# A change to a kernel

A Trainium2 kernel in raw Bass. Each change is traced through the code before it is run; then its result is given, and at the end why.

## The inputs

The reference program's inputs, by name, type and shape:

~~~text
x: float32 [4, 512, 256]
ctx_1024: float32 [4, 1601, 256]
L0_attn_Wq: float32 [256, 1024]
L0_attn_Wk: float32 [256, 1024]
L0_attn_Wv: float32 [256, 1024]
L0_attn_Wo: float32 [1024, 256]
L0_attn_bo: float32 [256]
L0_attn_rel_pos_bias: float32 [16, 256]
L0_xattn_Wq: float32 [256, 256]
L0_xattn_bq: float32 [256]
L0_xattn_Wkv: float32 [512, 256]
L0_xattn_bkv: float32 [512]
L0_xattn_q_gamma: float32 [16]
L0_xattn_k_gamma: float32 [16]
L0_ffn_classifier_weight: float32 [40, 256]
L0_ffn_e_score_correction_bias: float32 [40]
L0_ffn_gate_up_proj: float32 [40, 256, 256]
L0_ffn_down_proj: float32 [32, 256, 128]
~~~

## The kernel

This version passes the check below. Parts that the changes do not touch are left out, as marked.

~~~python
import math
from collections import namedtuple
from contextlib import ExitStack
import concourse.bass as bass
from concourse import mybir
F32 = mybir.dt.float32
F32R = mybir.dt.float32r
I32 = mybir.dt.int32
ALU = mybir.AluOpType
ACT = mybir.ActivationFunctionType
AX = mybir.AxisListType
P = 128
B, T, D = 4, 512, 256
KD = D // P
TT = T // P
# ... lines 16 to 23 left out
E_ROUTED, E_ALL, TOP_K, INTER = 32, 40, 6, 128
ROUTE_SCALE = 2.5
TILES = B * TT
# ... lines 27 to 52 left out
        last = dve.scalar_tensor_tensor(out=out, in0=tmp, scalar=1.5, in1=out,
                                        op0=ALU.add, op1=ALU.mult)
# ... lines 55 to 60 left out
        last = dve.bn_stats(stats[:, t, :], x[:, t, :])
    chain.then_wait(last)
    for t in range(tiles):
        last = dve.bn_aggr(mean_var[:, t, :], stats[:, t, :])
# ... lines 65 to 68 left out
        last = dve.tensor_scalar(out[:, t, :], x[:, t, :], mean_var[:, t, 0:1], rstd[:, t:t + 1],
                                 ALU.subtract, ALU.mult)
# ... lines 71 to 73 left out
def self_attention(nc, held, x, wq, wk, wv, wo, bo, bias_rev, ext_scratch, x1, rows, parts):
    STEPS = PAIRS * TT
    LAG_T = 2
    LAG_PV = 4
    SLOTS = 6
# ... lines 79 to 82 left out
    LOAD_X_AT = 15
# ... lines 84 to 89 left out
    LAST = STEPS * B + LOAD_X_AT + 1
# ... lines 91 to 104 left out
    for s in range(FIRST, LAST):
# ... lines 106 to 111 left out
    with ExitStack() as ctx:
# ... lines 113 to 118 left out
        ident = sb("ident", [P, P])
# ... lines 120 to 133 left out
        probs = sb("probs", [P, SLOTS, T])
# ... lines 135 to 205 left out
        def run_sync(sp, first_loads):
            sp.dma_start(xn[:], x[0].rearrange("(t p) d -> p t d", p=P)).then_inc(xn_in, 16)
            sp.dma_start(ext[:, P:P + BIAS_LEN], bias_rev).then_inc(bias_in, 16)
            for n, (r, w) in enumerate(zip(raw, (wq, wk, wv))):
# ... lines 210 to 226 left out
            for s in range(FIRST, LAST):
                b, i = divmod(s, STEPS)
                if 0 <= s < STEPS * B:
# ... lines 230 to 233 left out
                    if s < LANES * (1 + TILES):
                        lane, n = divmod(s, 1 + TILES)
                        sp.dma_start(parts[lane][n * P:(n + 1) * P, :], blank[:, 0:D]).then_inc(filled, 16)
# ... lines 237 to 256 left out
        def run_gpsimd(pool):
            pool.memset(ident[:], 0.0).then_inc(zeroed, 1)
            pool.wait_ge(zeroed, 1)
            pool.affine_select(out=ident[:], in_=ident[:], compare_op=ALU.not_equal, fill=1.0,
# ... lines 261 to 264 left out
            for s in range(STEPS * B):
                b, i = divmod(s, STEPS)
                for t in (2 * s, 2 * s + 1):
# ... lines 268 to 270 left out
                    pool.tensor_scalar(probs[:, t % SLOTS, 0:w], probs[:, t % SLOTS, 0:w],
# ... lines 272 to 276 left out
        def run_tensor(pe):
# ... lines 278 to 285 left out
            def fill(this):
# ... lines 287 to 290 left out
                if kind == "xt":
                    pe.wait_ge(xn_ready, b + 1)
                    for t in range(TT):
                        last = pe.transpose(pf[f % 2][:, t * P:(t + 1) * P],
                                            xn[:, t, i * P:(i + 1) * P], ident[:])
                elif kind in ("q", "k"):
                    which = "qk".index(kind)
# ... lines 298 to 318 left out
            def scores(s):
# ... lines 320 to 326 left out
                for n, (u, v) in enumerate(((q_hi, k_hi), (q_hi, k_lo), (q_lo, k_hi))):
# ... lines 328 to 333 left out
            def turn(t):
# ... lines 335 to 338 left out
                for k in range(r + 1):
                    last = pe.transpose(ptr[t % 2][:, k * P:(k + 1) * P],
                                        probs[:, t % SLOTS, k * P:(k + 1) * P], ident[:])
# ... lines 342 to 360 left out
            for s in range(FIRST, LAST):
# ... lines 362 to 370 left out
        def run_scalar(act):
# ... lines 372 to 389 left out
            def exps(t):
# ... lines 391 to 393 left out
                act.activation(probs[:, t % SLOTS, 0:w], probs[:, t % SLOTS, 0:w], ACT.Exp,
                               bias=neg_max[:, i:i + 1], scale=-1.0,
                               accum_out=sums[:, i:i + 1]).then_inc(exp_ready, 1)
            for n, (r, hi) in enumerate(zip(raw, w_hi)):
# ... lines 398 to 403 left out
            for s in range(FIRST + 1, LAST):
# ... lines 405 to 416 left out
        def run_vector(dve, first_halves, first_norm):
# ... lines 418 to 438 left out
            def biased(t):
# ... lines 440 to 443 left out
                if t >= SLOTS:
                    dve.wait_ge(pt_psum, t - SLOTS + 1)
                dve.wait_ge(s_psum, t + 1)
                dve.tensor_tensor_reduce(out=probs[:, t % SLOTS, 0:w], in0=ps[t % SCORES][:, 0:w],
# ... lines 448 to 484 left out
            for n, (r, hi, lo) in enumerate(zip(raw, w_hi, w_lo)):
# ... lines 486 to 492 left out
            for s in range(FIRST + 1, LAST):
# ... lines 494 to 532 left out
def cross_attention(nc, held, finished, psum_left, x1, ctx_t, wq_t, bq, wkv_t, bkv, q_gamma, k_gamma, x2, cls_t, score_bias, rows,
                    picked, sent):
    SAFE = 40.0
    ROWS = 2 * XD
    QUADS = H // 4
    KT = -(-M_KEYS // P)
    GROUPS = [(0, 4), (4, 8), (8, 12), (12, KT)]
    KB_OF = [0, 1, 0, 2]
    SLOTS = QUADS * KT
# ... lines 542 to 544 left out
    Q_RING = 6
    SPAN = 402
    SPAN_AT = [0, 400, 800, M_KEYS - SPAN]
    PLAN = [("kv", 0), ("kv", 1), ("kv", 2), ("kv", 3), ("o", 0), ("x", 0), ("x", 1), ("kv", 4),
            ("q", 0), ("q", 1), ("kv", 5), None, ("kv", 6), ("kt", 0), ("kt", 1), ("kv", 7),
            ("kt", 2), ("o", 0), ("kv", 8), ("kt", 3), ("kv", 9), ("kv", 10), ("kv", 11), ("kv", 12),
            ("qt", 0), ("qt", 1), ("qt", 2), ("qt", 3), ("kt", 4), ("kt", 5), ("o", 0), ("kt", 6),
            ("kt", 7), ("kt", 8), ("kt", 9), ("kt", 10), ("kt", 11), ("kt", 12), ("qt", 4), ("qt", 5),
            ("qt", 6), ("qt", 7), None, ("o", 0), None, None, None, None, None, None, None, None]
    RMS_AT = [4, 16, 23, 26]
    NORM_K_AT = [7, 8, 9, 10, 19, 20, 21, 22, 26, 27, 28, 29, 30]
    SPLIT_AFTER = 3
    CUTS = -(-KT // 2)
    CUT_AT = {4: 2, 6: 3, 12: 4, 17: 5, 21: 6}
    CUT_NEXT_AT = {31: 0, 33: 1}
    SQUARE_Q_AT = 10
    RMS_Q_AT = 11
    NORM_Q_AT = 14
    GAIN_Q_AT = 15
    CUT_Q_AT = [16, 29]
    LOAD_AT = {5: 4, 7: 5, 13: 6}
    LOAD_NEXT_AT = {18: 0, 22: 1, 32: 2, 34: 3}
    LOAD_X_AT = 15
    STORE_AT = 6
    NORM_X_AT = 44
    O_AT = 4
    PRO_BANKS = [6, 7, 0, 1, 2, 3, 4, 5]
    ROUTED = B - 1
    ROUTE = {(B - 2, 42): ("rx", 0, 0), (B - 2, 44): ("rx", 0, 1), (B - 2, 45): ("rl", 0, 0),
             (B - 2, 51): ("rk", 0, 0), (B - 1, 6): ("rx", 1, 0), (B - 1, 7): ("rx", 1, 1),
             (B - 1, 10): ("rl", 1, 0), (B - 1, 19): ("rk", 1, 0), (B - 1, 22): ("rx", 2, 0),
             (B - 1, 23): ("rx", 2, 1), (B - 1, 26): ("rl", 2, 0), (B - 1, 32): ("rk", 2, 0)}
    ROUTE_CONSTS_AT = (B - 2, 36)
    ROUTE_LOADS_AT = (B - 2, 30)
    ROUTE_LOAD_AT = {(B - 2, 30): 0, (B - 2, 32): 1, (B - 1, 16): 2}
    ROUTE_NORM_AT = {(B - 2, 38): 0, (B - 1, 1): 1, (B - 1, 17): 2}
    ROUTE_EXP_AT = {(B - 2, 48): 0, (B - 1, 12): 1, (B - 1, 28): 2}
# ... lines 582 to 587 stand in the diff
    FAR = 1.0e6
    def rows_of(c):
        return min(P, M_KEYS - c * P)
    def quad(j):
        b, r = divmod(j, SLOTS)
        return b, r // KT, r % KT, rows_of(r % KT)
    def slots_of(b):
        return range(O_AT + 1) if b == B else range(SLOTS)
    def step_of(b, s):
        if (b, s) in ROUTE:
            return ROUTE[b, s]
        step = PLAN[s]
        if step is None or step[0] == "o" and not (b >= 0 and b * SLOTS + s > KT):
            return None
        if step[0] != "o" and b + 1 >= B:
            return None
        return step
    fill_at, bank_at, left_by, holder = {}, {}, {}, {}
    act_out, dve_out, prepared, before = {}, {}, {}, {}
    n_act = n_dve = 0
    for b in range(-1, B + 1):
        for s in slots_of(b):
            group = (b * SLOTS + s - LAG_PV) // KT
            if group >= 0 and (b * SLOTS + s - LAG_PV) % KT == 0:
                left_by[group] = holder.get(6 + group % 2)
            if step_of(b, s) is None:
                continue
            kind = step_of(b, s)[0]
            f = len(fill_at)
            bank = PRO_BANKS[f % 8] if b < 0 else 7 - group % 2
            fill_at[b, s], bank_at[f], before[f] = f, bank, holder.get(bank)
            holder[bank] = f
            if kind in ("kt", "qt") or b < 0 and kind in ("x", "kv"):
                n_act += 1
            else:
                n_dve += 1
# ... lines 624 to 626 left out
    def fill_of(batch, kind, i):
        return fill_at[batch - 1, PLAN.index((kind, i))]
    with ExitStack() as ctx:
# ... lines 630 to 648 left out
        ident = sb("ident", [P, P])
# ... lines 650 to 656 left out
        place_i = sb("place_i", [P, ROUTED * TT, TOP_K], I32)
# ... lines 658 to 680 left out
        packed_area = k_area[:].rearrange("p n d -> p (n d)")[:, 0:ROUTED * TT * ROW]
# ... lines 682 to 696 left out
        at = ROUTED * TT * ROW
# ... lines 698 to 700 left out
        trash_at = piece(k_area[:], at + 160, ROUTED * TT * TOP_K).rearrange("p (t k) -> p t k", k=TOP_K)
# ... lines 702 to 707 left out
        banks = ctx.enter_context(nc.psum_tensor("xa_banks", [P, 8, 512], F32))
# ... lines 709 to 742 left out
        pv_done = sem("pv_done")
# ... lines 744 to 750 left out
        xr_in = [sem(f"xr_in{r}") for r in range(ROUTED)]
# ... lines 752 to 787 left out
        def run_sync(sp, first_weights):
# ... lines 789 to 792 left out
            for b in range(-1, B + 1):
                nb = b + 1
                for s in slots_of(b):
# ... lines 796 to 822 left out
                    if (b, s) == WEIGHTS_AT:
                        sp.wait_ge(pv_done, (B - 1) * SLOTS)
# ... lines 825 to 829 left out
        def run_gpsimd(pool, more_consts):
# ... lines 831 to 863 left out
                pool.tensor_tensor(k_tok[slot][0:m, :, XD:ROWS], heads,
                                   k_tok[slot][0:m, :, 0:XD].bitcast(F32), ALU.subtract
                                   ).then_inc(k_tok_ready, 1)
            def cut_q(batch, half):
                if half == 0:
                    pool.wait_ge(q_ready, batch + 1)
                else:
                    pool.wait_ge(prep_psum, fill_of(batch, "qt", 3) + 1)
                n = TT * H // 2
                twice = (q_heads[:, half * n:(half + 1) * n, :].unsqueeze(2)
                         .to_broadcast([P, n, 2, XD]))
                hi, lo = (q.rearrange("p t (h a d) -> p (t h) a d", a=2, d=XD)
                          for q in (q_hi, q_lo[:]))
                chain.then_wait(pool.tensor_copy(hi, twice))
                pool.tensor_tensor(lo, twice, hi.bitcast(F32), ALU.subtract
                                   ).then_inc(q_tok_ready, 1)
            def numbered(dst, pattern, base, channel):
                n = math.prod(count for _, count in pattern)
                chain.then_wait(pool.iota(numbers[:, 0:n], pattern=pattern, base=base,
                                          channel_multiplier=channel))
                made = numbers[:, 0:n]
                if len(pattern) == 2:
                    made = made.rearrange("p (a b) -> p a b", b=pattern[1][1])
                chain.then_wait(pool.tensor_copy(dst, made))
            def route_consts():
                pool.wait_ge(prep_psum, fill_of(B - 1, "kt", KT - 1) + 1)
                chain.then_wait(pool.memset(ones_f, 1.0))
                chain.then_wait(pool.tensor_copy(ones_r, ones_f))
                chain.then_wait(pool.affine_select(out=earlier_f, in_=ones_f, compare_op=ALU.is_gt, fill=0.0,
                                                   base=0, pattern=[[1, P]], channel_multiplier=-1))
                chain.then_wait(pool.tensor_copy(earlier_r, earlier_f))
                chain.then_wait(pool.memset(region_at[:, E_ROUTED:], FAR))
                numbered(region_at[:, 0:E_ROUTED], [[REGION, E_ROUTED]], 1, 0)
                numbered(trash_at, [[P * TOP_K, ROUTED * TT], [P, TOP_K]], TRASH, 1)
                numbered(meta[:, :, 2, :], [[1, ROUTED * TT], [0, TOP_K]], SPARE, TILES)
                pool.nop().then_inc(route_const, 1)
            def send(n):
# ... lines 901 to 906 stand in the diff
            pool.wait_ge(wkv_in, 16)
            chain.then_wait(pool.memset(ident[:], 0.0))
            chain.then_wait(pool.memset(xt[:, 0, 0:P], 0.0))
            pool.affine_select(out=ident[:], in_=ident[:], compare_op=ALU.not_equal, fill=1.0,
                               base=0, pattern=[[-1, P]], channel_multiplier=1
                               ).then_inc(const_ready, 1)
            pool.wait_ge(const_ready, 1)
            for j in range(4):
                chain.then_wait(pool.memset(xt[ROWS * j:ROWS * j + 1, 0, 0:P], 1.0))
            pool.tensor_copy(ones[:], xt[:, 0, 0:P]).then_inc(const_ready, 1)
            finished(pool)
            for v in v_one:
                last = pool.memset(v[:, :, :, XD:XD + 1], 1.0)
            last.then_inc(const_ready, 1)
            sends = 0
            for b in range(-1, B + 1):
                nb = b + 1
                for s in slots_of(b):
                    step = step_of(b, s)
                    if step is not None and step[0] == "o":
                        g = (b * SLOTS + s) // KT - 1
                        if g == QUADS * B - 1:
                            continue
                        if g % QUADS == 0:
                            pool.wait_ge(x_bv_ready, g // QUADS + 1)
                        wait_out(pool, fill_at[b, s])
                        cols = x_sb[:, :, (g % QUADS) * 4 * XD:(g % QUADS + 1) * 4 * XD]
                        pool.tensor_tensor(cols, cols, o_norm[:].rearrange("p t j d -> p t (j d)"),
                                           ALU.add).then_inc(x2_part, 1)
                    if 0 <= b < B and s == STORE_AT:
                        pool.wait_ge(x_in, 16 * (b + 1))
                        pool.tensor_tensor(x_sb[:], x_sb[:],
                                           bkv_row[:, D:2 * D].unsqueeze(1).to_broadcast([P, TT, D]),
                                           ALU.add).then_inc(x_bv_ready, 1)
                    if (b, s) == ROUTE_CONSTS_AT:
                        route_consts()
                    if (b, s) == MORE_CONSTS_AT:
                        more_consts(pool)
                    if b == B - 1 and s >= SEND_FROM:
                        while sends < min((s - SEND_FROM + 1) * SENDS_IN_16 // 16, ROUTED * TT * TOP_K):
                            send(sends)
                            sends += 1
                    if nb >= B:
                        continue
                    if nb >= 1 and step is not None and step[0] == "kv":
                        square_k(nb, step[1])
                    if s in NORM_K_AT:
                        norm_k(nb, NORM_K_AT.index(s))
                    if s in CUT_NEXT_AT and nb + 1 < B:
                        cut(nb + 1, CUT_NEXT_AT[s])
                    if nb == 0:
                        continue
                    if s + SPLIT_AFTER < SLOTS and (PLAN[s + SPLIT_AFTER] or ("", 0))[0] == "kt":
                        split_k(nb, PLAN[s + SPLIT_AFTER][1])
                    if s in CUT_AT:
                        cut(nb, CUT_AT[s])
                    if s == SQUARE_Q_AT:
                        wait_out(pool, fill_of(nb, "q", 1))
                        pool.tensor_tensor(xn[:].rearrange("p t (h d) -> p (t h) d", d=XD),
                                           q_heads, q_heads, ALU.mult).then_inc(q_sq_ready, 1)
                    if s in CUT_Q_AT:
                        cut_q(nb, CUT_Q_AT.index(s))
            while sends < ROUTED * TT * TOP_K:
                send(sends)
                sends += 1
        def run_tensor(pe):
            def keys_values(batch, c, bank):
                m, count, i = rows_of(c), CUTS * batch + c // 2, c % 2
                pe.wait_ge(ct_ready, count + 1)
                n = 0
                for k in range(KD):
                    for u, w in ((ct_hi, wkv_hi), (ct_hi, wkv_lo), (ct_lo, wkv_hi)):
                        last = pe.matmul(banks[0:m, bank, :], u[count % 2][:, k, i * P:i * P + m],
                                         w[:, k, :], start=(n == 0), stop=(n == 3 * KD - 1))
                        n += 1
                return last
            def turn_k(batch, c, bank):
                m = rows_of(c)
                pe.wait_ge(k_tok_ready, batch * KT + c + 1)
                for g in range(QUADS):
                    last = pe.transpose(banks[:, bank, g * P:g * P + m],
                                        k_tok[(batch * KT + c) % TURNED][0:m, 4 * g:4 * g + 4, :]
                                        .bitcast(F32).rearrange("p h d -> p (h d)"),
                                        ident[0:m, 0:m])
                return last
            def turn_x(batch, c, bank):
                pe.wait_ge(xn_ready, batch + 1)
                for t in range(TT):
                    last = pe.transpose(banks[:, bank, t * P:(t + 1) * P],
                                        xn[:, t, c * P:(c + 1) * P], ident[:])
# ... lines 997 to 1008 left out
            def turn_q(batch, n, bank):
                half, g, part = n // 4, n // 2 % 2, (q_hi, q_lo)[n % 2]
                pe.wait_ge(q_tok_ready, 2 * batch + half + 1)
                for t in range(TT):
                    last = pe.transpose(banks[:, bank, t * P:(t + 1) * P],
                                        part[:, t, g * P:(g + 1) * P].bitcast(F32), ident[:])
                return last
            def turn_heads(group, bank):
                for t in range(TT):
                    last = pe.transpose(banks[:, bank, t * P:(t + 1) * P],
                                        o_sb[:, t * P:(t + 1) * P], ident[:])
                return last
            def turn_row(r, c, bank):
                pe.wait_ge(xr_ready, r + 1)
                for t in range(TT):
                    last = pe.transpose(banks[:, bank, t * P:(t + 1) * P],
                                        packed[:, TT * r + t, c * P:(c + 1) * P], ident[:])
# ... lines 1026 to 1042 left out
            def prepare(b, s):
# ... lines 1044 to 1050 left out
                group = (b * SLOTS + s - LAG_PV) // KT
# ... lines 1052 to 1069 left out
                else:
                    last = turn_heads((b * SLOTS + s) // KT - 1, bank_at[f])
                last.then_inc(prep_psum, 1)
            def scores(j, shifted):
# ... lines 1074 to 1080 left out
                for k, q in enumerate(parts):
# ... lines 1082 to 1089 left out
            def times_v(j):
# ... lines 1091 to 1103 left out
                last.then_inc(pv_done, 1)
            def largest(b):
                if b >= 1:
                    pe.wait_ge(probs_ready, 2 * SLOTS * b)
# ... lines 1108 to 1121 left out
                for t in range(TT):
# ... lines 1123 to 1125 left out
                    for g in range(QUADS):
                        last = pe.transpose(banks[:, 4 + t % 2, g * P:(g + 1) * P],
                                            k_tok[t % 2][:, 4 * g:4 * g + 4, :]
                                            .bitcast(F32).rearrange("p h d -> p (h d)"), ident[:])
                    last.then_inc(shift_psum, 1)
                pe.wait_ge(shift_ready, TT * (b + 1))
            def run(b, shifted):
                for s in slots_of(b):
                    j = b * SLOTS + s
                    if 0 <= b < B:
                        scores(j, shifted)
                    if 0 <= j - LAG_PV < B * SLOTS:
# ... lines 1138 to 1156 left out
        def run_scalar(act):
# ... lines 1158 to 1188 left out
            def high_first(s):
# ... lines 1190 to 1198 left out
                if s + SPLIT_AFTER < SLOTS and (PLAN[s + SPLIT_AFTER] or ("", 0))[0] == "kt":
# ... lines 1200 to 1218 left out
                if s in CUT_Q_AT:
                    half, n = CUT_Q_AT.index(s), TT * H // 2
# ... lines 1221 to 1227 left out
            for b in range(-1, B):
                for s in slots_of(b):
# ... lines 1230 to 1233 left out
                    for n in range(2 * (b * SLOTS + s), 2 * (b * SLOTS + s) + 2) if b >= 0 else ():
                        _, _, _, m = quad(n // 2)
                        act.wait_ge(s_psum, n + 1)
                        if n >= RING:
                            act.wait_ge(pv_done, (n - RING) // 2 + 1)
# ... lines 1239 to 1266 left out
        def run_vector(dve):
# ... lines 1268 to 1278 left out
            def rms_part(part, squares, total, out, tmp, done):
                if part == 0:
# ... lines 1281 to 1283 left out
                elif part == 1:
# ... lines 1285 to 1290 left out
            def rms_k(batch, g, part):
                lo, hi = GROUPS[g]
                m, n = rows_of(lo), (hi - lo) * H
                if part == 0:
                    dve.wait_ge(sq_ready, batch * KT + hi)
                if part == 1 and batch >= 1:
                    dve.wait_ge(k_tok_ready, (batch - 1) * KT + hi)
                rms_part(part, sq[0:m, sq_at(lo):sq_at(lo) + hi - lo, :].rearrange("p t (h d) -> p (t h) d", h=H),
# ... lines 1299 to 1352 left out
            def pack(r, f, ranks):
# ... lines 1354 to 1356 left out
                if r == ROUTED - 1:
# ... lines 1358 to 1371 left out
            def evacuate(b, s):
# ... lines 1373 to 1422 left out
                else:
                    group = (b * SLOTS + s) // KT - 1
# ... lines 1425 to 1458 left out
            def low_first(s):
                if s + SPLIT_AFTER < SLOTS and (PLAN[s + SPLIT_AFTER] or ("", 0))[0] == "kt":
# ... lines 1461 to 1474 left out
                if s in CUT_Q_AT:
                    half, n = CUT_Q_AT.index(s), TT * H // 2
# ... lines 1477 to 1484 left out
            for b in range(-1, B + 1):
# ... lines 1486 to 1491 left out
                for s in slots_of(b):
# ... lines 1493 to 1495 left out
                    j = b * SLOTS + s - LAG_PV
                    if j >= 0 and j % KT == KT - 1:
                        group = j // KT
                        dve.wait_ge(pv_done, j + 1)
# ... lines 1500 to 1507 left out
                    for g, at in enumerate(RMS_AT):
# ... lines 1509 to 1522 left out
                                          ).then_inc(q_ready, 1)
                    if s == NORM_X_AT and nb + 1 < B:
                        normalise_x(nb + 1)
        def through(eng):
            eng.wait_ge(x2_part, QUADS * B)
        def stored(eng):
            eng.wait_ge(xr_out, 16 * ROUTED)
        def sent_ready(eng):
            eng.wait_ge(row_ready, ROUTED)
        return (Programs(run_sync, run_gpsimd, run_tensor, run_scalar, run_vector), first_loads, first_halves,
                first_norm, Kept(x_sb, cls, bias_row, router_in, through, stored, sent_ready))
def experts(nc, held, kept, sent, x2, gate_up_p, down_p, rows, parts, picked, out):
    SENTINELS = 2
    LAST = B - 1
    HUGE = 3.0e38
    FAR = 1.0e6
    TO_TILES = 1.5 * 2 ** 23 * P
    ZEROS = 16
    X_RING = 6
    T_RING = 3
    H_RING = 3
    W_RING = 3
    Y_RING = 16
    SCATTERS = 8
    SUM_LOADS = TILES // 2
    EARLY = 40
    AHEAD = 2
    SENT_BEFORE = LAST * TT * TOP_K
    ALONE = 12
    TOKENS_AT = {56: 0, 72: 1, 88: 2}
    FIRST_WEIGHTS = 22
    EARLY_STEPS = 24
    SKIPS = {"x": 4096, "to_send": 4608 + 288 + 14 * D * 4 - TILES * D * 4}
    CHUNK = 2
    CLOSED = 104
    LANE_OF = [t % LANES if t < CLOSED else 1 + (t - CLOSED) % (LANES - 1) for t in range(N_TILES)]
    BEFORE_IN_LANE = [max((n for n in range(t) if LANE_OF[n] == LANE_OF[t]), default=None) for t in range(N_TILES)]
    LAST_IN_FIRST = max(t for t in range(N_TILES) if LANE_OF[t] == 0)
    FIRST_LANE_AT = {112: 0, 115: 1, 118: 2, 121: 3}
    SUMS_PE = [1, 4]
    SUM_ORDER = [0, 2, 1, 3, 5, 4, 6, 7]
    with ExitStack() as ctx:
        def sb(name, shape, dt=F32):
            return ctx.enter_context(nc.sbuf_tensor("mo_" + name, shape, dt))
        def skip(name, n=None):
            sb("skip_" + name, [P, (SKIPS[name] if n is None else n) // 4])
        def sem(name):
            return held.enter_context(nc.semaphore("mo_" + name))
        scores = sb("scores", [P, TT, E_ALL])
        ident = sb("ident", [P, P])
        ones = sb("ones", [P, P])
        ones_r = sb("ones_r", [P, P], F32R)
        earlier = sb("earlier", [P, P])
        earlier_r = sb("earlier_r", [P, P], F32R)
        numbers = sb("numbers", [P, E_ROUTED * TILES], I32)
        region_at = sb("region_at", [P, E_ALL])
        trash_at = sb("trash_at", [P, TT, TOP_K])
        spare_no = sb("spare_no", [P, TT, TOP_K])
        tile_no = sb("tile_no", [P, 1])
        spare_at = sb("spare_at", [P, N_TILES])
        is_late = sb("is_late", [P, 1])
        late_rows = sb("late_rows", [P, 1])
        caps = sb("caps", [P, 2])
        first_row = sb("first_row", [P, 2])
        skip("end_consts", 2432)
        skip("x")
        packed = sb("packed", [P, TT, ROW])
        xt = sb("xt", [P, KD, T])
        same = sb("same", [P, TT, TOP_K, E_ALL])
        choice = sb("choice", [P, TT, E_ALL + SENTINELS])
        left = sb("left", [P, TT, E_ALL + SENTINELS])
        top = sb("top", [P, TT, 8])
        mask = sb("mask", [P, TT, E_ALL], F32R)
        counted = sb("counted", [P, TT, E_ALL], F32R)
        weights = sb("weights", [P, TT, E_ALL])
        place = sb("place", [P, TT, E_ALL])
        six = sb("six", [P, TT, 8])
        place_i = sb("place_i", [P, TT, TOP_K], I32)
        zero_w = sb("zero_w", [P, TT])
        stats = sb("stats", [P, TT, 6])
# ... lines 1603 to 1633 left out
        acc = sb("acc", [P, TT * LAST, D])
# ... lines 1635 to 1641 left out
        own_x = kept.x_sb
        banks = ctx.enter_context(nc.psum_tensor("mo_banks", [P, 8, 512], F32))
# ... lines 1644 to 1677 left out
        out_ready = sem("out_ready")
        sum_psum = sem("sum_psum")
        out_done = sem("out_done")
        meta = packed[:, :, D:].rearrange("p t (a k) -> p t a k", k=TOP_K)
        def tokens(c):
            t = CHUNK * c
            chunk = own_x[:, t - TT * LAST:t - TT * LAST + CHUNK, :] if t >= TT * LAST else acc[:, t:t + CHUNK, :]
            return chunk.rearrange("p t d -> p (t d)")
        def part(c, lane, n=1):
            at = (c * (LANES - 1) + lane - 1) * CHUNK * D
            return w_all[:, at:at + n * CHUNK * D]
# ... lines 1689 to 1696 left out
        def lane_rows(lane):
            return parts[lane][SPARE:, :].rearrange("(p t) d -> p (t d)", p=P)
        def tile_landed(eng, t):
            eng.wait_ge(y_sent[t % SCATTERS], 16 * (t // SCATTERS + 1))
        def run_sync(sp):
            kept.through(sp)
            load_weights(sp, FIRST_WEIGHTS, E_ROUTED)
            for i in range(2):
                at = i * E_ROUTED // 2 * D
                sp.dma_start(w_all[:, DOWN_AT + at:DOWN_AT + at + E_ROUTED // 2 * D],
                             down_p[:, at:at + E_ROUTED // 2 * D]).then_inc(w_in, 16)
            kept.stored(sp)
            sp.wait_ge(sent[0], 16 * SENT_BEFORE)
            sp.wait_ge(steer_ready, 1)
            for t in range(N_TILES):
                if t == EARLY:
                    sp.wait_ge(sent[1], 16 * TT * TOP_K)
                if t in TOKENS_AT:
                    b = TOKENS_AT[t]
                    sp.dma_start(acc[:, TT * b:TT * (b + 1), :], x2[b].rearrange("(t p) d -> p t d", p=P)
                                 ).then_inc(acc_in, 16)
                if t in FIRST_LANE_AT:
                    b = FIRST_LANE_AT[t]
                    if b == 0:
                        tile_landed(sp, LAST_IN_FIRST)
                    sp.dma_start(first_lane[:, TT * b:TT * (b + 1), :].rearrange("p t d -> p (t d)"),
                                 lane_rows(0)[:, TT * b * D:TT * (b + 1) * D]).then_inc(lane_in, 16)
                if t >= X_RING:
                    sp.wait_ge(t_psum, t - X_RING + 1)
                    sp.wait_ge(own_ready, t - X_RING + 1)
                at = sp.value_load(steer[0:1, t:t + 1], min_val=1, max_val=IDLE)
                sp.dma_start(xs[:, t % X_RING, :], rows[bass.ds(at, P), :]).then_inc(xs_in[t % X_RING], 16)
            for i in range(SCATTERS):
                sp.wait_ge(y_sent[i], 16 * (N_TILES // SCATTERS))
            for c in range(TILES // CHUNK):
                for lane in range(1, LANES):
                    sp.dma_start(part(c, lane), lane_rows(lane)[:, c * CHUNK * D:(c + 1) * CHUNK * D]
                                 ).then_inc(parts_in[c], 16)
            out_v = out.rearrange("b (t p) d -> p (b t) d", p=P)
            for b in range(B):
                sp.wait_ge(out_ready, 1 + max(SUM_ORDER.index(c) for c in range(TT * (b + 1) // CHUNK)))
                sp.dma_start(out_v[:, TT * b:TT * (b + 1), :],
                             own_x[:] if b == LAST else acc[:, TT * b:TT * (b + 1), :]).then_inc(out_done, 16)
            sp.wait_ge(out_done, 16 * B)
        def more_consts(pool):
            chain = Chain(pool, pool_chain)
            def numbered(dst, pattern, base, channel):
                n = math.prod(count for _, count in pattern)
                chain.then_wait(pool.iota(numbers[:, 0:n], pattern=pattern, base=base,
                                          channel_multiplier=channel))
                made = numbers[:, 0:n]
                if len(pattern) == 2:
                    made = made.rearrange("p (a b) -> p a b", b=pattern[1][1])
                chain.then_wait(pool.tensor_copy(dst, made))
            chain.then_wait(pool.memset(ident[:], 0.0))
            chain.then_wait(pool.affine_select(out=ident[:], in_=ident[:], compare_op=ALU.not_equal,
                                               fill=1.0, base=0, pattern=[[-1, P]], channel_multiplier=1))
            pool.memset(ones[:], 1.0).then_inc(const_ready, 1)
            pool.wait_ge(const_ready, 1)
            chain.then_wait(pool.tensor_copy(ones_r[:], ones[:]))
            chain.then_wait(pool.affine_select(out=earlier[:], in_=ones[:], compare_op=ALU.is_gt, fill=0.0,
                                               base=0, pattern=[[1, P]], channel_multiplier=-1))
            chain.then_wait(pool.tensor_copy(earlier_r[:], earlier[:]))
            chain.then_wait(pool.memset(region_at[:, E_ROUTED:], FAR))
            numbered(region_at[:, 0:E_ROUTED], [[REGION, E_ROUTED]], 1, 0)
            numbered(trash_at[:], [[P * TOP_K, TT], [P, TOP_K]], TRASH + TT * LAST * TOP_K * P, 1)
            numbered(spare_no[:], [[1, TT], [0, TOP_K]], SPARE + TT * LAST, TILES)
            numbered(tile_no[:], [[0, 1]], 0, 1)
            numbered(spare_at[:], [[0, N_TILES]], 0, 1)
            chain.then_wait(pool.tensor_scalar(is_late[:], tile_no[:], float(EARLY), None, ALU.is_ge))
            pool.tensor_scalar(late_rows[:], is_late[:], -float(P), None, ALU.mult)
            pool.memset(caps[:, 0:1], float(IDLE))
            pool.memset(caps[:, 1:2], float(E_ROUTED - 1))
            pool.memset(first_row[:, 1:2], 0.0)
            pool.nop().then_inc(const_ready, 1)
        def early_tiles(pool):
            chain = Chain(pool, early_ready)
            late = is_late[:].to_broadcast([P, E_ROUTED])
            pool.memset(choice[:, :, E_ALL:], HUGE)
            for i in range(3):
                pool.memset(early_n[i][:, 0:ZEROS], 0.0)
                last = pool.memset(all_n[i][:, 0:ZEROS], 0.0)
            chain.then_wait(last)
# ... lines 1780 to 1818 left out
        def run_gpsimd(pool):
# ... lines 1820 to 1823 left out
            for n in range(TT * TOP_K):
                t, k = divmod(n, TOP_K)
                pool.indirect_dma_start(
                    out=rows, out_offset=bass.IndirectOffsetOnAxis(ap=place_i[:, t, k:k + 1], axis=0),
                    in_=packed[:, t, :], in_offset=None).then_inc(sent[1], 16)
# ... lines 1829 to 1832 left out
        def run_tensor(pe):
            def keep_busy(n):
                for _ in range(n):
                    pe.matmul(banks[:, 3, 0:P], ident[:], ident[:], start=True, stop=True)
# ... lines 1837 to 1844 left out
            keep_busy(3)
            kept.through(pe)
            for c in range(KD):
                for t in range(TT):
                    last = pe.transpose(banks[:, c, t * P:(t + 1) * P], own_x[:, t, c * P:(c + 1) * P], ident[:])
                last.then_inc(xt_psum, 1)
            keep_busy(2)
# ... lines 1852 to 1857 left out
            keep_busy(20)
# ... lines 1859 to 1870 left out
            keep_busy(8)
# ... lines 1872 to 1874 left out
            keep_busy(16)
            pe.wait_ge(steer_ready, 1)
            pe.wait_ge(w_in, 16 * 5)
            def turn_rows(t):
                pe.wait_ge(xs_in[t % X_RING], 16 * (t // X_RING + 1))
                if t >= 2:
                    pe.wait_ge(t_out, t - 1)
                for c in range(KD):
                    last = pe.transpose(banks[:, t % 2, c * P:(c + 1) * P],
                                        xs[:, t % X_RING, c * P:(c + 1) * P], ident[:])
                last.then_inc(t_psum, 1)
            def front(t):
                pe.wait_ge(t_out, t + 1)
                pe.wait_ge(gu_ready, t + 1)
                if t >= 2:
                    pe.wait_ge(h_ready, t - 1)
                for half in range(2):
                    for c in range(KD):
                        at = c * 2 * INTER + half * INTER
                        last = pe.matmul(banks[:, 2 + t % 2, half * P:(half + 1) * P],
                                         gu[t % W_RING][:, at:at + INTER], xs_t[t % T_RING][:, c, :],
                                         start=(c == 0), stop=(c == KD - 1))
                last.then_inc(gu_psum, 1)
            def back(t, e):
                pe.wait_ge(h_ready, t + 1)
                if t >= 2:
                    pe.wait_ge(y_ready, t - 1)
                pe.matmul(banks[:, 4 + t % 2, 0:D], hidden_t[t % H_RING][:],
                          w_all[:, bass.ds(e * D + DOWN_AT, D)],
                          start=True, stop=True).then_inc(y_psum, 1)
            chosen = []
            for t in range(AHEAD):
                turn_rows(t)
            for t in range(N_TILES + 2):
                if t < N_TILES:
                    chosen.append(pe.value_load(steer[0:1, N_TILES + t:N_TILES + t + 1],
                                                min_val=0, max_val=E_ROUTED - 1))
                    if t + AHEAD < N_TILES:
                        turn_rows(t + AHEAD)
                    front(t)
                if t >= 2:
                    back(t - 2, chosen[t - 2])
            for n, c in enumerate(SUMS_PE):
                parts_landed(pe, c)
                if n >= 2:
                    pe.wait_ge(out_ready, SUM_ORDER.index(SUMS_PE[n - 2]) + 1)
                for lane in range(1, LANES):
                    last = pe.matmul(banks[:, n % 2, 0:CHUNK * D], ident[:], part(c, lane),
                                     start=(lane == 1), stop=(lane == LANES - 1))
                last.then_inc(sum_psum, 1)
        def run_scalar(act):
            act.wait_ge(early_psum, 1)
            act.activation(counts[:], banks[:, 2, 0:E_ROUTED], ACT.Copy).then_inc(early_out, 1)
            for c in range(KD):
                act.wait_ge(xt_psum, c + 1)
                act.activation(xt[:, c, :], banks[:, c, :], ACT.Copy).then_inc(xt_out, 1)
            act.wait_ge(shifted, 1)
            act.activation(scores[:], scores[:], ACT.Exp).then_inc(exp_ready, 1)
            act.wait_ge(const_ready, 2)
            act.activation(silu[0][:, 0:1], ident[:, 0:1], ACT.Silu)
            def copy_rows(t):
                act.wait_ge(t_psum, t + 1)
                if t >= T_RING:
                    act.wait_ge(gu_psum, t - T_RING + 1)
                act.activation(xs_t[t % T_RING][:].rearrange("p c n -> p (c n)"), banks[:, t % 2, 0:KD * P],
                               ACT.Copy).then_inc(t_out, 1)
            def copy_weights(t):
                e = act.value_load(steer[0:1, N_TILES + t:N_TILES + t + 1], min_val=0, max_val=E_ROUTED - 1)
                if t >= W_RING:
                    act.wait_ge(gu_psum, t - W_RING + 1)
                act.activation(gu[t % W_RING][:], w_all[:, bass.ds(e * (KD * 2 * INTER), KD * 2 * INTER)], ACT.Copy
                               ).then_inc(gu_ready, 1)
            act.wait_ge(steer_ready, 1)
            act.wait_ge(w_in, 16 * 5)
            for t in range(AHEAD):
                copy_weights(t)
                copy_rows(t)
            for t in range(N_TILES):
                if t + AHEAD < N_TILES:
                    copy_weights(t + AHEAD)
                    copy_rows(t + AHEAD)
                act.wait_ge(gu_psum, t + 1)
                if t >= 2:
                    act.wait_ge(h_ready, t - 1)
                act.activation(silu[t % 2][:], banks[:, 2 + t % 2, 0:P], ACT.Silu).then_inc(silu_ready, 1)
        def run_vector(dve):
            chain = Chain(dve, dve_chain)
            def normalise(t):
                return dve.tensor_scalar(packed[:, t, 0:D], own_x[:, t, :], mean_var[:, t, 0:1], rstd[:, t:t + 1],
# ... lines 1964 to 1966 left out
            for t in range(TT):
                last = dve.bn_stats(stats[:, t, :], own_x[:, t, :])
# ... lines 1969 to 2032 left out
            dve.tensor_tensor(diag[:], ident[:].unsqueeze(1).to_broadcast([P, 2, P]),
# ... lines 2034 to 2068 left out
                chain.then_wait(dve.tensor_reduce(own[:, t:t + 2, :], hits[:], AX.X, ALU.add))
                dve.tensor_tensor(dest[:, t:t + 2], own[:, t:t + 2, 1], spare_at[:, t:t + 2], ALU.max
                                  ).then_inc(own_ready, 2)
            def gate(t):
                dve.wait_ge(silu_ready, t + 1)
                if t >= H_RING:
                    dve.wait_ge(y_psum, t - H_RING + 1)
                dve.tensor_tensor(hidden_t[t % H_RING][:], banks[:, 2 + t % 2, P:2 * P], silu[t % 2][:], ALU.mult
                                  ).then_inc(h_ready, 1)
            def weigh(t):
                dve.wait_ge(y_psum, t + 1)
                if t >= Y_RING:
                    tile_landed(dve, t - Y_RING)
                dve.tensor_scalar(y[t % Y_RING][:], banks[:, 4 + t % 2, 0:D], own[:, t, 0:1], None, ALU.mult
                                  ).then_inc(y_ready, 1)
            for t in range(N_TILES):
                if t % 2 == 0:
                    owned(t)
                gate(t)
                if t >= 2:
                    weigh(t - 2)
            weigh(N_TILES - 2)
            weigh(N_TILES - 1)
            chain.then_wait(dve.tensor_reduce(zero_w[:], weights[:, :, E_ROUTED:], AX.X, ALU.add))
            for t in range(TT):
                last = dve.scalar_tensor_tensor(out=own_x[:, t, :], in0=packed[:, t, 0:D],
                                                scalar=zero_w[:, t:t + 1], in1=own_x[:, t, :],
                                                op0=ALU.mult, op1=ALU.add)
            chain.then_wait(last)
            dve.wait_ge(acc_in, 16 * LAST)
            dve.wait_ge(lane_in, 16 * B)
            for b in range(B):
                held = own_x[:] if b == LAST else acc[:, TT * b:TT * (b + 1), :]
                last = dve.tensor_tensor(held, held, first_lane[:, TT * b:TT * (b + 1), :], ALU.add)
            chain.then_wait(last)
            for c in SUM_ORDER:
                if c in SUMS_PE:
                    n = SUMS_PE.index(c)
                    dve.wait_ge(sum_psum, n + 1)
                    dve.tensor_tensor(tokens(c), banks[:, n % 2, 0:CHUNK * D], tokens(c), ALU.add
                                      ).then_inc(out_ready, 1)
                    continue
                parts_landed(dve, c)
                chain.then_wait(dve.tensor_tensor(part(c, 1), part(c, 1), part(c, 2), ALU.add))
                chain.then_wait(dve.tensor_tensor(tokens(c), tokens(c), part(c, 3), ALU.add))
                dve.tensor_tensor(tokens(c), tokens(c), part(c, 1), ALU.add).then_inc(out_ready, 1)
        return Programs(run_sync, run_gpsimd, run_tensor, run_scalar, run_vector), first_weights, more_consts
def decoder_layer(nc, x, ctx_t, wq, wk, wv, wo, bo, bias_rev, xwq_t, xbq, xwkv_t, xbkv, q_gamma,
                  k_gamma, cls_t, score_bias, gate_up_p, down_p, out):
    ext_scratch = nc.dram_tensor("extended_bias", (H, T + P), F32).ap()
    x1 = nc.dram_tensor("x1", (B, T, D), F32).ap()
    x2 = nc.dram_tensor("x2", (B, T, D), F32).ap()
    rows = nc.dram_tensor("rows", (TRASH + TILES * TOP_K * P, ROW), F32).ap()
    parts = [nc.dram_tensor(f"parts{i}", (SPARE + B * T, D), F32).ap() for i in range(LANES)]
    with nc.sbuf_tensor("picked", [P, E_ALL], F32R) as picked, nc.semaphore("sent0") as sent0, \
            nc.semaphore("sent1") as sent1:
        layers(nc, x, wq, wk, wv, wo, bo, bias_rev, ext_scratch, x1, rows, parts, ctx_t, xwq_t, xbq, xwkv_t,
               xbkv, q_gamma, k_gamma, x2, cls_t, score_bias, picked, (sent0, sent1), gate_up_p, down_p, out)
def layers(nc, x, wq, wk, wv, wo, bo, bias_rev, ext_scratch, x1, rows, parts, ctx_t, xwq_t, xbq, xwkv_t,
           xbkv, q_gamma, k_gamma, x2, cls_t, score_bias, picked, sent, gate_up_p, down_p, out):
    with ExitStack() as held:
        own, weights_used, finished, psum_left = self_attention(
            nc, held, x, wq, wk, wv, wo, bo, bias_rev, ext_scratch, x1, rows, parts)
        cross, first_loads, first_halves, first_norm, kept = cross_attention(
            nc, held, finished, psum_left, x1, ctx_t, xwq_t, xbq, xwkv_t, xbkv, q_gamma, k_gamma, x2, cls_t,
            score_bias, rows, picked, sent)
        mixed, first_weights, more_consts = experts(
            nc, held, kept, sent, x2, gate_up_p, down_p, rows, parts, picked, out)
        with nc.Block() as block:
            @block.sync
            def _(sp):
                own.sync(sp, first_loads)
                cross.sync(sp, first_weights)
                mixed.sync(sp)
            @block.gpsimd
            def _(pool):
                own.gpsimd(pool)
                cross.gpsimd(pool, more_consts)
                mixed.gpsimd(pool)
# ... lines 2148 to 2198 left out
~~~

## The check

Each version is built for the chip and then run in the instruction-level simulator with its race detector on. The run must end, and the outputs must be finite and agree with the reference within bounds. A version can fail by a data race, a semaphore race, a deadlock, NaN or inf, wrong values, a read of memory that it has not written, or a refusal by the build. The simulator fills memory that was never written with NaN and refuses most reads of bytes that still belong to an earlier tile.

## Change 1, to the kernel above

~~~diff
--- before.py
+++ after.py
@@ -582,6 +582,7 @@
     ROUTE_STORE_AT = {(B - 1, 5): 0, (B - 1, 20): 1, (B - 1, 36): 2}
     SEND_FROM = 2
     SENDS_IN_16 = 24
+    IN_FLIGHT = 2
     WEIGHTS_AT = (B - 1, 21)
     MORE_CONSTS_AT = (B - 2, 44)
     HUGE = 3.0e38
@@ -901,6 +902,8 @@
                 t, k = divmod(n, TOP_K)
                 if n % (TT * TOP_K) == 0:
                     pool.wait_ge(row_ready, t // TT + 1)
+                if n >= IN_FLIGHT:
+                    pool.wait_ge(sent[0], 16 * (n - IN_FLIGHT + 1))
                 pool.indirect_dma_start(
                     out=rows, out_offset=bass.IndirectOffsetOnAxis(ap=place_i[:, t, k:k + 1], axis=0),
                     in_=packed[:, t, :], in_offset=None).then_inc(sent[0], 16)
~~~

### Trace

1. The diff, hunk by hunk.
 - Hunk 1 adds a local constant `IN_FLIGHT = 2` in `cross_attention`. No buffer, bank or shape changes.
 - Hunk 2, inside `send(n)`, adds `pool.wait_ge(sent[0], 16 * (n - IN_FLIGHT + 1))` for n >= 2, before the indirect DMA that increments `sent[0]` by 16. It touches the semaphore `sent0` and the gpsimd queue.

2. Name and scope. `send` is nested in `run_gpsimd`, itself nested in `cross_attention`, so `IN_FLIGHT` is a plain closure constant. `sent` is a parameter of `cross_attention` and receives `(sent0, sent1)` from `decoder_layer`. A wait takes no tensor operand, so no memory rule applies. The name closes.

3. The users of `sent[0]`. The printed increment is `.then_inc(sent[0], 16)` in `send`. The printed wait before the change is `sp.wait_ge(sent[0], 16 * SENT_BEFORE)` in `experts`. `SENT_BEFORE = LAST * TT * TOP_K` = 3 * 4 * 6 = 72, and `send` runs n = 0..71, because `ROUTED * TT * TOP_K` = 72 as well. That wait therefore asks for 1152, the whole total: it can be met only when every one of the 72 DMAs has posted all its increments. The last batch goes to `sent[1]`, whose printed wait `16 * TT * TOP_K` is also a total (24 DMAs, 384).

4. First trips. With `SEND_FROM = 2` and `SENDS_IN_16 = 24`, batch B-1 = 3 allows (s-1)*24//16 sends: 1 at s = 2, 3 at s = 3, 4 at s = 4.
 - n = 0: waits `row_ready` 1, issues.
 - n = 1: issues with no wait on n = 0, so DMAs 0 and 1 may both be in flight.
 - n = 2: waits for `sent[0]` >= 16*(2-2+1) = 16, while up to 32 increments are outstanding.

5. Can the new wait block for ever? At n the DMAs 0..n-1 have been issued, giving 16n in the end, and the threshold is 16(n-1). For n = 2 that is 16 of 32; for n = 36, 560 of 576; for n = 71, 1120 of 1136. The DMAs need nothing further from the Pool program after their issue, so the threshold is always reached. Deadlock closes.

6. Which increments meet the wait at n = 2? The Trainium skill's page "DMA: Bandwidth & Descriptors" says a DMA's 16 is made of separate +1 posts from engines that finish independently, and that two DMAs in flight on one semaphore can reach a multiple of 16 before the earlier one has fully landed. Here 16 may be sixteen posts of DMA 0, or for example ten of DMA 0 and six of DMA 1. Does issue order on the one Pool queue settle it? The same page says that DMAs through the same engine and queue are not ordered in completion and that nothing orders the 16 engines. It does not settle it.

7. Middle and last trips. At n = 36 the earlier wait, at n = 35, required 544 of 560, so it too did not pin down which DMA was complete; DMAs 34 and 35 are outstanding and 560 can be made of a mix. At n = 71 the same holds with 1120 of 1136. Every new wait, 70 of them, is one increment group short of the total issued, and so ambiguous.

8. Does the ambiguity touch data? `send` reads `place_i[:, t, k:k + 1]` and `packed[:, t, :]`, which the new wait does not license anyone to overwrite. The row consumers on the sync queue still wait for 1152. So no value depends on the early pass. The flaw remains in the semaphore itself: the wait is met by different increments on different schedules.

9. Printed code elsewhere avoids this form: `xs_in[t % X_RING]` and `y_sent[t % SCATTERS]` use one semaphore per slot. `tile_landed` waits on its slot's own semaphore. This agrees with the rule rather than proving it.

10. Remaining places. The Pool's neighbours, `norm_k`, `cut_q` and the "o" adds, are merely later. The second loop, `while sends < ROUTED * TT * TOP_K`, calls the same `send` and continues the count. No shape or SBUF space alters.

11. Weighing. Deadlock, wrong values and memory faults close. The partial waits on a semaphore shared by two DMAs in flight stay open, first at n = 2 with threshold 16. The forecast is a semaphore race, reported at that wait.

Verdict before the run: it fails with a semaphore race (chance of passing: 8 in 100).

### Result

The version failed with a semaphore race.

~~~text
SemaphoreRace: Pool (I-3823) waits for semaphore $100 sent0 >= 16, which can be met by Pool (I-3817) (incremented it to 16) and also by Pool (I-3820) (incremented it to 32): on hardware the wait may pass after either.
~~~

## Trying a fix

Step 6 found this. Pool (I-3823) is the wait at n = 2 on $100 `sent0` for 16; I-3817 and I-3820, each adding 16, are sends 0 and 1. Each wait must count every increment issued before it; draining in groups keeps `sent[0]` and its total of 1152.

~~~diff
--- before.py
+++ after.py
@@ -903,6 +903,6 @@
                 if n % (TT * TOP_K) == 0:
                     pool.wait_ge(row_ready, t // TT + 1)
-                if n >= IN_FLIGHT:
-                    pool.wait_ge(sent[0], 16 * (n - IN_FLIGHT + 1))
+                if n >= IN_FLIGHT and n % IN_FLIGHT == 0:
+                    pool.wait_ge(sent[0], 16 * n)
                 pool.indirect_dma_start(
                     out=rows, out_offset=bass.IndirectOffsetOnAxis(ap=place_i[:, t, k:k + 1], axis=0),
~~~

At n = 2, 4, ..., 70 the threshold 16 * n equals the full sum of DMAs 0..n-1, so no partial mix can meet it; later increments are issued after the wait. At most two DMAs stay in flight. Those DMAs need nothing more from Pool, so no deadlock follows, and the sync wait for 1152 still finds its total. The remaining risk is an ordering in left-out lines, which is small. Chance of passing: 94 in 100.

The patched version passed the check.

The pass bears out the race on `sent0` and its cure; the simulator settles nothing about the chip. The bound of two sends in flight holds only now: in change 1 a mix of posts could meet the wait while sends 0 and 1 were both unfinished, and send 2 would have been the third in flight. The price is that the intended rolling window becomes pairs: send 2 now waits for send 1 too, which gives up part of the overlap. The try's "Each wait must count every increment issued before it" is too strong as a general rule: an increment that the wait does not count is also safe when it is ordered after the increments that the wait counted. It is needed here because nothing orders the posts of send 1 after those of send 0. With one semaphore per slot, as `xs_in[t % X_RING]`, a wait would count only the sends of its own slot.

## Why change 1 failed

The deciding rule comes from the message: a wait that different increments can meet is a race. The Trainium skill's DMA page gives the ground, as step 6 says. Before the change the only printed wait on `sent[0]` was the one for the total of 72 sends, so every increment counted.

On a chip the wait could pass early, but no printed read or overwrite relies on it and `rows` are still read after 1152. The earlier kernel had no bound at all. So likely only the checker objects (not run).

The trace in hindsight. The forecast was right, and for the real cause. Step 6 decided it, on the count of step 4.

Step 7 is false in "DMAs 34 and 35 are outstanding": the wait at send 35 passes with 544 of 560, so up to sixteen missing posts may belong to 34 or to earlier sends, and either named send may have finished. The 70 waits, 560 of 576 and 1120 of 1136 recount correctly.

The result settles the race at 16; it does not test step 5's claim that no deadlock follows, which the counts support. The patched version ended its run with waits for full totals, which supports the view that the DMAs finish without further help from Pool. Step 8 rests on printed lines only.

Step 10 is false in calling `norm_k` and `cut_q` "merely later": sends are issued only from batch B-1 on, where `if nb >= B: continue` skips both, so all their calls come before send 0. Its second loop sends nothing either, since (49-1)*24//16 = 72 sends are already issued at s = 49 of the 52 slots. Neither slip touches the forecast.

To carry over. When a wait is added to throttle DMAs that share one semaphore, compare its threshold with the total of all increments issued by then: below that total, different DMAs can meet it, unless earlier waits settle their order. A wait for the full total is unambiguous, even where no data depends on the throttle.
